# A change to a kernel

A Trainium2 kernel in raw Bass. Each change is traced through the code before it is run; then its result is given, and at the end why.

## The inputs

The reference program's inputs, by name, type and shape:

~~~text
L0_attn_resid: float32 [4, 512, 512]
L0_attn_Wq: float32 [512, 512]
L0_attn_Wk: float32 [512, 128]
L0_attn_Wv: float32 [512, 128]
L0_attn_Wo: float32 [512, 512]
L0_ffn_W_gate: float32 [1376, 512]
L0_ffn_W_up: float32 [1376, 512]
L0_ffn_W_down: float32 [512, 1376]
~~~

## The kernel

This version passes the check below. Parts that the changes do not touch are left out, as marked.

~~~python
from contextlib import ExitStack
import concourse.bass as bass
from concourse import mybir
F32 = mybir.dt.float32
F32R = mybir.dt.float32r
BF16 = mybir.dt.bfloat16
AXIS = mybir.AxisListType
ALU = mybir.AluOpType
ACT = mybir.ActivationFunctionType
P = 128
B, T, D = 4, 512, 512
NKV, GROUP, DH = 8, 4, 16
F = 1376
TT, KC = T // P, D // P
QT = D // P
KVW = NKV * DH
FT = -(-F // P)
FW = [min(P, F - P * f) for f in range(FT)]
FIRST = (D + 2 * KVW) // (2 * P)
SCALE = float(DH) ** -0.5
EPS = 1e-5
MASKED = -1.0e30
LOWEST = -3.0e38
CHUNK_N = [T - P * c for c in range(TT)]
CHUNK_AT = [sum(CHUNK_N[:c]) for c in range(TT + 1)]
HEADS_OF = [T // n for n in CHUNK_N]
# ... lines 27 to 35 stand in the diff
ROWS_M = ROWS + 2
RING = 6
DMA = 16
N_ROPE = 1 + QT
HALF = DH // 2
PAIR_HEADS = P // HALF
PV_AT = {(1, 1): (-1, (2, 3)), (3, 3): (0, (0, 1))}
# ... lines 43 to 46 left out
def pieces_at(units):
    at, done = {}, {}
    for place, (kind, k, first) in enumerate(units):
        steps = [gap(first + n) for n in range(1 if kind in "TU" else 4)]
        for piece in range(4):
            at.setdefault(steps[min(piece, len(steps) - 1)], []).append((place, kind, k, piece))
        done[steps[-1]] = (place, kind, k)
    return at, done
QKV_UNITS = [("R", 0, 0), ("R", 1, 5), ("R", 2, 10), ("R", 3, 15), ("R", 4, 20), ("V", 0, 25), ("U", 0, 30)]
NEXT_T = [("T", 0, 32), ("T", 1, 34), ("T", 2, 36), ("T", 3, 38)]
LAST_UNITS = [("W", 0, 10), ("W", 1, 15), ("W", 2, 20), ("W", 3, 25), ("T", 0, 33), ("T", 1, 35), ("T", 2, 37),
# ... lines 58 to 66 stand in the diff
REST_STEP = (3, PAIR_AT[0] + 4, PAIR_AT[0] + 7, PAIR_AT[1] + 4, PAIR_AT[1] + 7)
PRE_REST = (3, 6, 8)
PRE_STEPS = PAIR_STEPS
LO_SLOT = {7: 0, 14: 1, 15: 2, 22: 3, 25: 4}
NEXT_XT = {26: 0, 27: 1, 29: 2, 31: 3}
LAST_XT = {26: 0, 28: 1, 29: 2, 30: 3}
LAST_O = {26: 5, 30: 6}
# ... lines 74 to 79 left out
                19: [(1, 3)]}
O_LOAD = {9: [(2, 0)], 10: [(2, 1)], 11: [(2, 2), (2, 3)], 13: [(3, 0)], 14: [(3, 1)], 15: [(3, 2), (3, 3)]}
W_DONE = 10
STATS_AFTER, MEAN_AFTER, NORMAL_AFTER = 1, 2, 3
FFN_LOAD, FFN_HI, FFN_LO = (2, 3, 6, 7), 19, 25
def masked_by_max(n, heads):
    return heads == 1 and n >= 2
def positive(count):
    return not isinstance(count, int) or count > 0
def last_in_bank(k):
    if k >= S_BANKS:
# ... lines 91 to 99 stand in the diff
    def __init__(self, nc, ctx):
        def sb(name, shape, dt=F32):
            return ctx.enter_context(nc.sbuf_tensor(name, shape, dt))
        def sem(name):
            return ctx.enter_context(nc.semaphore(name))
        sb("front", [P, 96])
        self.wo = [sb(f"wo_{p}", [P, KC, D], F32R) for p in ("hi", "lo")]
# ... lines 107 to 134 left out
def load_o_chunk(sp, d, to, b, t, c):
    o = d["o"][b].rearrange("g (j s w) t -> s (g j) w t", j=GROUP, s=2)[0]
    heads, at = slice(P // DH * c, P // DH * (c + 1)), slice(P * t, P * (t + 1))
    sp.dma_start(to.o_in[:, t % 2, c], o[heads, :, at]).then_inc(to.o_loaded[t % 2], DMA)
    sp.dma_start(to.inverse[:, t % 2, c], d["inverse"][b, heads, at].unsqueeze(1).broadcast_to(
# ... lines 140 to 146 left out
def ctx_high(act, to, b, t, parts):
    act.wait_ge(to.ctx_scaled, TT * b + t + 1)
    act.copy(parts[0][:], to.o_in[:, t % 2]).then_inc(to.ctx_hi_ready, 1)
# ... lines 150 to 168 left out
def row_sums(d, b):
    return d["o"][b].rearrange("g (j s w) (k t) -> s w (g j) k t", j=GROUP, s=2, k=TT)[1, 0]
def row_inverses(d, b):
    return d["inverse"][b].rearrange("h (k t) -> (h k) t", k=TT)
def phase_1(nc, d, to):
    with ExitStack() as ctx:
        def sb(name, shape, dt=F32):
            return ctx.enter_context(nc.sbuf_tensor(name, shape, dt))
        def psum(name, shape):
            return ctx.enter_context(nc.psum_tensor(name, shape, F32))
        def sem(name):
            return ctx.enter_context(nc.semaphore(name))
        ident = to.ident
        mask_q = sb("mask_q", [P, GROUP, P], BF16)
# ... lines 183 to 196 left out
        v_next = sb("v_next", [P, TT, KVW])
        v_ones = sb("v_ones", [P, TT, NKV, 2 * DH])
        q_rows = [sb(f"q_rows{r}", [ROWS_M, GROUP, T], BF16) for r in range(RING)]
        k_rows = [sb(f"k_rows{r}", [ROWS_M, T], BF16) for r in range(RING)]
        probs = sb("probs", [P, 2, GROUP, CHUNK_AT[TT]])
        o_sb = sb("o_sb", [P, 2, T])
# ... lines 203 to 210 stand in the diff
        rstd = sb("rstd", [P, TT])
        carrier = sb("carrier", [P, 2, TT])
        w_raw = probs[:].rearrange("p r j t -> p (r j t)")[:, 0:KC * (D + 2 * KVW)].rearrange("p (c n) -> p c n", c=KC)
        ps_s = psum("ps_s", [P, S_BANKS, T])
        ps_t = psum("ps_t", [P, S_BANKS, T])
        ps_o = psum("ps_o", [P, T])
        ps_d = psum("ps_d", [P, T])
        def dense_bank(unit):
            if isinstance(unit, int) and unit < PRE_DENSE and unit % PRE_BANKS:
                return ps_t[:, unit % PRE_BANKS - 1]
            return ps_d[:]
# ... lines 222 to 235 left out
        dense_ready = sem("dense_ready")
        dense_evacuated = sem("dense_evacuated")
# ... lines 238 to 241 left out
        r_top_ready = sem("r_top_ready")
        r_lo_ready = sem("r_lo_ready")
        r_stored = [sem(f"r_stored{k}") for k in range(N_ROPE)]
        v_ready = sem("v_ready")
        rows_staged = [sem(f"rows_staged{r}") for r in range(RING)]
        scores_ready = sem("scores_ready")
# ... lines 248 to 253 stand in the diff
        probs_masked = sem("probs_masked")
        pv_done = sem("pv_done")
        o_evacuated = sem("o_evacuated")
        wo_loaded = sem("wo_loaded")
        wo_hi_ready = sem("wo_hi_ready")
        wo_split = sem("wo_split")
# ... lines 260 to 265 left out
        LAST_UNIT0 = UNIT0[B - 1]
        R_STORE = (2 * PARTS * DMA,) + (PARTS * DMA,) * QT
        ROW_DMAS = 2 * PARTS * DMA
        def o_tile(b, g):
            if isinstance(b, int) and b == B - 1 and g == NKV - 1:
# ... lines 271 to 276 left out
        def r_unit(b, k):
            return UNIT0[b - 1] + k if b else KC + k
# ... lines 279 to 299 left out
        def _(sp):
# ... lines 301 to 304 left out
            for at, name, width in ((D, "wk", KVW), (0, "wq", D), (D + KVW, "wv", KVW)):
                sp.dma_start(w_raw[:, :, at:at + width],
                             d[name].rearrange("(c p) n -> p c n", p=P)).then_inc(w_loaded[name], DMA)
            sp.dma_start(cos[:], d["cos"]).then_inc(tables_loaded, DMA)
            sp.dma_start(sin[:], d["sin"]).then_inc(tables_loaded, DMA)
            sp.dma_start(d["wo_raw"], d["wo"]).then_inc(raw_copied, DMA)
            def copy_raw(n):
                name = ("wg", "wu", "wd")[n // 4]
                rows = d[name].shape[0] // 4
                at = slice(rows * (n % 4), rows * (n % 4 + 1))
# ... lines 315 to 321 stand in the diff
                    sp.wait_ge(r_stored[1 + g // 2], R_STORE[1] * (b + 1))
                    sp.wait_ge(r_stored[2 + g // 2], R_STORE[1] * (b + 1))
                r = n % RING
                heads = d["q_parts"][b, GROUP * g:GROUP * (g + 1)]
                at = 0
                for part in range(PARTS):
                    times = PARTS - part
                    rows = slice(at, at + DH * times)
                    if "k" in tiles:
                        sp.dma_start(k_rows[r][rows], d["k_parts"][b, g, part].unsqueeze(0).broadcast_to(
                            [times, DH, T])).then_inc(rows_staged[r], DMA)
                    if "q" in tiles:
                        sp.dma_start(q_rows[r][rows], heads[:, 0:times].rearrange("j p w t -> (p w) j t")
# ... lines 335 to 345 stand in the diff
                to_dram = d["o"][b, g] if g >= 0 else d["o"][b - 1, NKV - 1]
                sp.dma_start(to_dram, o_tile(b, g)).then_inc(to.last_o_stored if last else o_stored[g % 2], DMA)
            def load_sums(b):
                for stored in o_stored:
                    sp.wait_ge(stored, DMA * NKV // 2 * (b + 1))
                sp.dma_start(sums[:], row_sums(d, b)).then_inc(sums_loaded, DMA)
# ... lines 352 to 366 left out
            def prepare_batch_0(slot):
                if slot in FFN_LOAD:
                    c = FFN_LOAD.index(slot)
                    if c == 0:
                        sp.wait_ge(dense_ready, LAST_UNIT0)
                    for at, name in ((0, "wg_raw"), (FIRST * P, "wu_raw")):
                        sp.dma_start(w_lo[:, c, at:at + FIRST * P].bitcast(F32),
# ... lines 374 to 378 left out
                if slot == W_DONE + 1 + TT * t and 0 <= t < TT - 2:
                    sp.wait_ge(dense_evacuated, w_unit(t) + 1)
                    load_residual(sp, d, to, 0, t + 2)
            def iteration(b, has_next):
                for slot in range(TT * NKV):
                    g, i = slot // TT, slot % TT
                    n = NKV * b + g
# ... lines 386 to 393 left out
                    if i == 0 and n + 3 < GROUPS:
                        stage_rows((n + 3) // NKV, (n + 3) % NKV, n + 3)
                    if i == 1 and n + 1 < GROUPS:
# ... lines 397 to 409 left out
                if not has_next:
                    store_o(b, NKV - 1)
            sp.wait_ge(rows_cleared, RING)
# ... lines 413 to 424 left out
            for r, stored in enumerate(o_stored):
                sp.wait_ge(stored, DMA * (NKV // 2 * B - r))
            for k, stored in enumerate(r_stored):
# ... lines 428 to 430 left out
        def _(pool):
# ... lines 432 to 435 left out
            pool.memset(ident_b[:], 0.0)
# ... lines 437 to 439 left out
            for tile in (ident, ident_b):
# ... lines 441 to 445 left out
            nc.gpsimd.affine_select(out=mask_q[:], in_=mask_q[:], compare_op=ALU.is_ge, fill=MASKED, base=0,
                                    pattern=[[0, GROUP], [-1, P]], channel_multiplier=1).then_inc(consts_ready, 1)
            pool.wait_ge(consts_ready, 1)
            def layernorm_scale(b, tiles=slice(0, TT)):
# ... lines 450 to 467 left out
            def rotate_keys(b, s):
                r = rot[:, 0, 0]
                if s == 0:
                    rot_free(b, 0)
                    pool.wait_ge(dense_evacuated, r_unit(b, 0) + 1)
# ... lines 473 to 479 left out
            def rotate_pair(b, pair, s):
                k, at = 1 + 2 * pair, PAIR_AT[pair]
                first, second = rot[:, k % 2, 0], rot[:, (k + 1) % 2, 0]
                if s == 0:
                    rot_free(b, k)
                    pool.wait_ge(dense_evacuated, r_unit(b, k) + 1)
                    rope_op(b, at, first, raw[:, 0], cos[:], ALU.mult)
                elif s == 1:
                    rot_free(b, k + 1)
                    rope_op(b, at + 1, second, raw[:, 0], sin[:], ALU.mult)
                elif s == 2:
                    pool.wait_ge(dense_evacuated, r_unit(b, k + 1) + 1)
                    rope_op(b, at + 2, turned[:], raw[:, 1], sin[:], ALU.mult)
                elif s == 3:
                    rope_op(b, at + 3, first, first, turned[:], ALU.subtract)
                elif s == 4:
                    rest_op(b, at + 4, k)
                elif s == 5:
                    rope_op(b, at + 5, turned[:], raw[:, 1], cos[:], ALU.mult)
                elif s == 6:
                    rope_op(b, at + 6, second, second, turned[:], ALU.add)
                else:
                    rest_op(b, at + 7, k + 1)
# ... lines 503 to 507 left out
            layernorm_scale(0, slice(0, 2))
            pool.wait_ge(rstd_ready, 1)
            layernorm_scale(0, slice(2, 4))
            pool.wait_ge(rstd_ready, 2)
            for r in range(RING // 2, RING):
                pool.memset(k_rows[r][ROWS:ROWS_M], -1.0).then_inc(rows_cleared, 1)
            pool.wait_ge(rows_cleared, RING)
            pool.wait_ge(tables_loaded, 2 * DMA)
            layernorm_scale(1)
            pool.wait_ge(xn_ready, TT * 2)
            for s in range(KEY_STEPS + PAIR_STEPS, KEY_STEPS + 2 * PAIR_STEPS):
# ... lines 519 to 525 stand in the diff
                                        pattern=[[0, GROUP], [1, P]], channel_multiplier=-1).then_inc(probs_masked, 1)
            def iteration(b, has_next):
                for slot in range(TT * NKV):
                    if b + 2 < B and slot == MEAN_SLOT + 1:
                        layernorm_scale(b + 2)
                    t = (slot - W_DONE - MEAN_AFTER) // TT
                    if not has_next and slot == W_DONE + MEAN_AFTER + TT * t and 0 <= t < TT:
# ... lines 533 to 535 left out
                    if has_next:
                        for s, at in enumerate(ROPE_SLOT):
                            if at == slot:
# ... lines 539 to 543 left out
        def _(act):
            def xt_high(unit, kc):
                act.wait_ge(dense_ready, unit + 1)
                nc.scalar.copy(xt_hi[:, kc], dense_bank(unit)).then_inc(xt_hi_ready, 1)
            def keys_turned(unit):
                act.wait_ge(dense_ready, unit + 1)
                nc.scalar.mul(raw[0:P // 2, 1], dense_bank(unit)[P // 2:P], -1.0).then_inc(turned_ready, 1)
                nc.scalar.copy(raw[P // 2:P, 1], dense_bank(unit)[0:P // 2]).then_inc(turned_ready, 1)
            def raw_rows(b, k, unit):
# ... lines 553 to 559 left out
                act.wait_ge(dense_ready, unit + 1)
                act.wait_ge(dense_evacuated, unit)
                nc.scalar.copy(raw[:, max(k - 1, 0) % 2], dense_bank(unit)).then_inc(dense_evacuated, 1)
            def rotated_top(b, k):
# ... lines 564 to 569 left out
                nc.scalar.copy(r_top[:, r], rot[:, r].bitcast(BF16).rearrange("p w (t two) -> p w t two", two=2)[:, :, :, 1]
                               ).then_inc(r_top_ready, 1)
            def v_features(unit):
                act.wait_ge(dense_ready, unit + 1)
                act.wait_ge(dense_evacuated, unit)
                nc.scalar.copy(v_t[:], dense_bank(unit)).then_inc(dense_evacuated, 1)
            def v_evacuate(unit):
                act.wait_ge(dense_ready, unit + 1)
                act.wait_ge(dense_evacuated, unit)
                nc.scalar.copy(v_next[:].rearrange("p t n -> p (t n)"), dense_bank(unit)).then_inc(dense_evacuated, 1)
            def v_place(b, unit):
                act.wait_ge(dense_evacuated, unit + 1)
                nc.scalar.copy(v_ones[:, :, :, 0:DH].rearrange("p t h w -> p (t h) w"),
                               v_next[:].rearrange("p t (h w) -> p (t h) w", w=DH)).then_inc(v_ready, 1)
            def max_high(n):
# ... lines 585 to 602 stand in the diff
                nc.scalar.activation(
                    probs[:, g % 2, heads * u:heads * (u + 1), CHUNK_AT[c]:CHUNK_AT[c + 1]],
                    ps_t[:, pos % S_BANKS, 0:heads * CHUNK_N[c]].rearrange("p (j t) -> p j t", j=heads),
                    ACT.Exp, scale=SCALE).then_inc(exp_done, 1)
            def o_evacuate(b, g):
                act.wait_ge(pv_done, NKV * b + g + 1)
                if positive(NKV // 2 * b + g // 2):
                    act.wait_ge(o_stored[g % 2], DMA * (NKV // 2 * b + g // 2))
                nc.scalar.copy(o_tile(b, g), ps_o[:]).then_inc(o_evacuated, 1)
            def first_ctx_high(t):
                if t >= 2:
                    act.wait_ge(dense_ready, w_unit(t - 2) + 1)
                ctx_high(act, to, 0, t, first_ctx(t))
            def dense_read(b, place, kind, k):
                unit = UNIT0[b] + place
# ... lines 618 to 620 left out
                    raw_rows(b + 1, k, unit)
                elif kind == "V":
                    v_features(unit)
                elif kind == "U":
                    v_evacuate(unit)
            def iteration(b, has_next):
                done = pieces_at(UNITS_IN[b])[1]
# ... lines 628 to 635 stand in the diff
                            v_place(b, UNIT0[b - 1] + 6 if b else KC + N_ROPE + 1)
                    for u in range(GROUP // HEADS_OF[i]):
                        exponential(b, g, i, u)
                        if i == 0 and u == 0 and n + 1 < GROUPS:
                            max_high(n + 1)
                        for j in range(HEADS_OF[i] * u, HEADS_OF[i] * (u + 1)):
                            if (slot, j) in done:
# ... lines 643 to 647 left out
                    if not has_next and WO_HI <= slot < WO_HI + KC:
                        c = slot - WO_HI
                        act.wait_ge(wo_loaded, KC * DMA)
                        nc.scalar.copy(to.wo[0][:, c], to.wo[1][:, c].bitcast(F32)).then_inc(wo_hi_ready, 1)
                    if not has_next and FFN_HI <= slot < FFN_HI + KC:
                        c = slot - FFN_HI
                        act.wait_ge(ffn_loaded, 2 * KC * DMA)
                        nc.scalar.copy(w_hi[:, c], w_lo[:, c].bitcast(F32)).then_inc(ffn_hi_ready, 1)
            act.wait_ge(w_loaded["wk"], DMA)
            nc.scalar.copy(w_hi[:, :, D:D + KVW], w_raw[:, :, D:D + KVW]).then_inc(w_hi_ready, 1)
# ... lines 658 to 660 left out
            for c in range(KC):
                nc.scalar.copy(w_hi[:, c, 0:D], w_raw[:, c, 0:D]).then_inc(w_hi_ready, 1)
            act.wait_ge(w_loaded["wv"], DMA)
            nc.scalar.copy(w_hi[:, :, D + KVW:], w_raw[:, :, D + KVW:]).then_inc(w_hi_ready, 1)
# ... lines 665 to 672 left out
            v_evacuate(KC + N_ROPE + 1)
            act.wait_ge(consts_ready, 1)
            v_place(0, KC + N_ROPE + 1)
            for kc in range(KC):
                xt_high(KC + N_ROPE + 2 + kc, kc)
            rotated_top(0, 3)
# ... lines 679 to 685 stand in the diff
        @block.vector
        def _(dve):
            swap = [(p + DH // 2) % DH + DH * (p // DH) for p in range(32)]
            def layernorm_stats(b, t):
                dve.wait_ge(x_loaded[t], DMA * (b + 1))
                nc.vector.bn_stats(stats[:, t], x_in[:, t]).then_inc(ln_stats, 1)
# ... lines 692 to 699 left out
            def xt_low(b, kc, unit):
                dve.wait_ge(xt_hi_ready, KC * b + kc + 1)
                nc.vector.tensor_tensor(xt_lo[:, kc], dense_bank(unit), xt_hi[:, kc].bitcast(F32),
                                        ALU.subtract).then_inc(dense_evacuated, 1)
            def rotated_low(b, k):
                r = k % 2
                rest_done(dve, b, k)
                if k >= 2:
                    dve.wait_ge(r_stored[k - 2], R_STORE[k - 2] * (b + 1))
                elif b:
                    dve.wait_ge(r_stored[N_ROPE - 1 - k], R_STORE[1] * b)
                nc.vector.tensor_tensor(r_low[:, r], rot[:, r, 1], top_bits(rot[:, r, 1]), ALU.subtract
                                        ).then_inc(r_lo_ready, 1)
            def row_max(n, g, i, between=()):
                heads, width = HEADS_OF[i], CHUNK_N[i]
                for u in range(GROUP // heads):
                    at = GROUP * (TT - 1 - i) + heads * u
                    dve.wait_ge(scores_ready, BANKS_OF * n + BANK_AT[i] + u + 1)
                    bank = ps_s[:, (BANK_AT[i] + u) % S_BANKS, 0:heads * width]
                    if masked_by_max(n, heads):
                        nc.vector.tensor_tensor_reduce(out=bank, in0=bank, in1=mask_row[:, T - width:T], scale=1.0,
                                                       scalar=LOWEST, op0=ALU.add, op1=ALU.max,
                                                       accum_out=m_raw[:, g % 2, at:at + 1]).then_inc(max_done, 1)
                    else:
                        nc.vector.tensor_reduce(out=m_raw[:, g % 2, at:at + heads], op=ALU.max, axis=AXIS.X,
                                                in_=bank.rearrange("p (j t) -> p j t", j=heads)).then_inc(max_done, 1)
                    if u < len(between):
                        between[u]()
            def max_low(n):
# ... lines 729 to 734 stand in the diff
                    dve.wait_ge(inverse_stored, DMA * b)
                nc.vector.reciprocal(sums[:], sums[:]).then_inc(inverse_ready, 1)
            def split_wo(c):
                dve.wait_ge(wo_hi_ready, c + 1)
                nc.vector.tensor_tensor(to.wo[1][:, c], to.wo[1][:, c].bitcast(F32), to.wo[0][:, c].bitcast(F32),
                                        ALU.subtract).then_inc(wo_split, 1)
# ... lines 741 to 743 left out
            def first_residual(t):
                dve.wait_ge(dense_ready, w_unit(t) + 1)
                add_residual(dve, to, 0, t, ps_d[:], x_in).then_inc(dense_evacuated, 1)
            def first_statistics(t):
                dve.wait_ge(dense_evacuated, w_unit(t) + 1)
# ... lines 749 to 754 left out
            def last_xt(kc):
                unit = LAST_UNIT0 + TT + kc
                dve.wait_ge(dense_ready, unit + 1)
                nc.vector.tensor_copy(xt_hi[:, kc], dense_bank(unit)).then_inc(xt_hi_ready, 1)
                xt_low(B, kc, unit)
            def last_output(g):
                dve.wait_ge(pv_done, NKV * (B - 1) + g + 1)
                if g < NKV - 1:
                    dve.wait_ge(o_stored[g % 2], DMA * (NKV // 2 * (B - 1) + g // 2))
                nc.vector.tensor_copy(o_tile(B - 1, g), ps_o[:]).then_inc(o_evacuated, 1)
            def next_work(b, slot):
                work = []
                if slot in LO_SLOT:
                    work.append(lambda: rotated_low(b + 1, LO_SLOT[slot]))
                if b + 2 < B:
# ... lines 770 to 775 left out
                    if slot in NEXT_XT:
                        work.append(lambda: xt_low(b + 2, NEXT_XT[slot], UNIT0[b] + len(QKV_UNITS) + NEXT_XT[slot]))
# ... lines 778 to 796 left out
            def iteration(b, has_next):
                for slot in range(TT * NKV):
                    g, i = slot // TT, slot % TT
                    n = NKV * b + g
                    others = next_work(b, slot) if has_next else batch_0_work(slot)
                    if positive(b) and slot == INVERSE_SLOT:
# ... lines 803 to 808 stand in the diff
                    for work in others:
                        work()
            def split_w(n, lo, raw, hi):
                dve.wait_ge(w_hi_ready, n)
                nc.vector.tensor_tensor(lo, raw, hi.bitcast(F32), ALU.subtract).then_inc(w_split, 1)
            def first_keys():
                dve.wait_ge(turned_ready, 2)
                nc.vector.tensor_tensor(rot[:, 0, 0], dense_bank(KC), cos[:], ALU.mult).then_inc(dense_evacuated, 1)
# ... lines 817 to 823 left out
            def first_pair():
                first, second, a, b = rot[:, 1, 0], rot[:, 0, 0], dense_bank(KC + 1), dense_bank(KC + 2)
                dve.wait_ge(dense_ready, KC + 2)
# ... lines 827 to 829 left out
                dve.wait_ge(dense_ready, KC + 3)
# ... lines 831 to 834 left out
                dve.wait_ge(r_lo_ready, 1)
                nc.vector.tensor_tensor(second, a, sin[:], ALU.mult).then_inc(dense_evacuated, 1)
                first_rest(1)
                nc.vector.tensor_tensor(turned[:], b, cos[:], ALU.mult).then_inc(dense_evacuated, 1)
                rotated_low(0, 1)
                dve.wait_ge(dense_evacuated, KC + 3)
# ... lines 841 to 847 stand in the diff
                for t in tiles:
                    layernorm_stats(0, t)
                layernorm_mean(0, tiles)
            for t in range(TT):
                layernorm_apply(0, t)
            split_w(1, w_lo[:, :, D:D + KVW], w_raw[:, :, D:D + KVW], w_hi[:, :, D:D + KVW])
            for kc in range(KC):
# ... lines 855 to 860 left out
            rotated_low(0, 0)
# ... lines 862 to 864 left out
            layernorm_mean(1)
            for t in range(TT):
                layernorm_apply(1, t)
            for kc in range(KC):
                xt_low(1, kc, KC + N_ROPE + 2 + kc)
            row_max(0, 0, 0)
# ... lines 871 to 877 stand in the diff
                iteration(b, b < B - 1)
            last_output(NKV - 1)
        @block.tensor
        def _(pe):
            PRODUCTS = ((0, 0), (0, 1), (1, 0))
            W, X = (w_hi, w_lo), (xt_hi, xt_lo)
            def bank_free(unit, piece):
                read = unit - PRE_BANKS + 1 if isinstance(unit, int) and unit < PRE_DENSE else unit
                if piece == 0 and positive(read):
                    pe.wait_ge(dense_evacuated, read)
            def transposed_x(b, kc, unit, t):
                if t == 0:
                    pe.wait_ge(xn_ready, TT * (b + 1))
                bank_free(unit, t)
                mm = nc.tensor.transpose(dense_bank(unit)[:, P * t:P * (t + 1)], xn[:, t, P * kc:P * (kc + 1)], ident[:])
                if t == TT - 1:
                    mm.then_inc(dense_ready, 1)
            def project(kind, k, unit, c):
                at = D + KVW if kind == "V" else D if k == 0 else P * (k - 1)
                if kind == "R" and k == 0 and (c == 0 or unit == KC):
                    pe.wait_ge(dense_evacuated, c + 1 if unit == KC else unit)
                bank_free(unit, c)
                for n, (w, x) in enumerate(PRODUCTS):
                    mm = nc.tensor.matmul(dense_bank(unit), W[w][:, c, at:at + P], X[x][:, c, :], start=(c == 0 and n == 0),
                                          stop=(c == KC - 1 and n == 2))
                if c == KC - 1:
                    mm.then_inc(dense_ready, 1)
            def transposed_v(unit, t):
                if t == 0:
                    pe.wait_ge(dense_evacuated, unit)
                bank_free(unit, t)
                mm = nc.tensor.transpose(dense_bank(unit)[:, KVW * t:KVW * (t + 1)], v_t[:, P * t:P * (t + 1)],
                                         ident[0:KVW, 0:KVW])
                if t == TT - 1:
                    mm.then_inc(dense_ready, 1)
            def first_out(t, unit, c):
# ... lines 914 to 916 left out
                bank_free(unit, c)
                for n, (x, w) in enumerate(PRODUCTS):
                    mm = nc.tensor.matmul(ps_d[:], first_ctx(t)[x][:, c, :], to.wo[w][:, c, :],
                                          start=(c == 0 and n == 0), stop=(c == KC - 1 and n == 2))
                if c == KC - 1:
                    mm.then_inc(dense_ready, 1)
# ... lines 923 to 929 left out
                else:
                    project(kind, k, unit, piece)
            def scores(b, g, i, j):
                n = NKV * b + g
                r, q = n % RING, TT - 1 - i
                heads, width = HEADS_OF[i], CHUNK_N[i]
                u, place = j // heads, j % heads
                if i == 0 and j == 0:
                    pe.wait_ge(rows_staged[r], ROW_DMAS * (n // RING + 1))
                before = BANKS_OF * n + last_in_bank(BANK_AT[i] + u) + 1
                if place == 0 and positive(before):
                    pe.wait_ge(max_done, before)
                bank = ps_s[:, (BANK_AT[i] + u) % S_BANKS, 0:heads * width].rearrange("p (j t) -> p j t", j=heads)
                mm = nc.tensor.matmul(bank[:, place], q_rows[r][0:ROWS, j, P * q:P * (q + 1)], k_rows[r][0:ROWS, 0:width],
                                      start=(place == 0), stop=masked_by_max(n, heads))
                if masked_by_max(n, heads):
                    mm.then_inc(scores_ready, 1)
# ... lines 947 to 962 stand in the diff
                heads, width = HEADS_OF[c], CHUNK_N[c]
# ... lines 964 to 972 stand in the diff
                                 k_rows[r][:, P * c:P * (c + 1)], q_rows[r][:, heads * u:heads * (u + 1), P * c:T],
                                 start=True, stop=True).then_inc(scores_t_ready, 1)
            def weighted_v(b, g, c):
                n = NKV * b + g
                pe.wait_ge(probs_masked, TT * n + c + 1)
                if c == 0:
                    if positive(n):
                        pe.wait_ge(o_evacuated, n)
                    if g == 0:
                        pe.wait_ge(v_ready, b + 1)
                for j in range(GROUP):
                    mm = nc.tensor.matmul(ps_o[32 * j:32 * j + 2 * DH, P * c:T], v_ones[:, c, g % NKV, :],
# ... lines 985 to 988 left out
            def iteration(b, has_next):
                pieces = pieces_at(UNITS_IN[b])[0]
                for slot in range(TT * NKV):
                    g, i = slot // TT, slot % TT
                    n = NKV * b + g
                    for j in range(GROUP):
                        scores_t(b, g, i, j)
                        if n + 2 < GROUPS:
                            scores((n + 2) // NKV, (n + 2) % NKV, i, j)
                        if (i, j) in PV_AT:
                            after, chunks = PV_AT[i, j]
                            for c in chunks if n + after >= 0 else ():
# ... lines 1001 to 1008 stand in the diff
            pe.wait_ge(consts_ready, 1)
            split_for = {KC: 1, KC + 1: KC + 1, KC + N_ROPE: KC + 2}
            for t in range(TT):
                pe.wait_ge(xn_ready, t + 1)
                for kc in range(KC):
                    mm = nc.tensor.transpose(dense_bank(kc)[:, P * t:P * (t + 1)], xn[:, t, P * kc:P * (kc + 1)], ident[:])
                    if t == TT - 1:
                        mm.then_inc(dense_ready, 1)
            for unit in range(KC, PRE_DENSE):
                kind, k, of = ("R", unit - KC, 0) if unit < KC + N_ROPE else (
                    "V", 0, 0) if unit == KC + N_ROPE else ("U", 0, 0) if unit == KC + N_ROPE + 1 else (
                    "T", unit - KC - N_ROPE - 2, 1)
                if unit in split_for:
                    pe.wait_ge(w_split, split_for[unit])
                for piece in range(4):
                    dense(of, kind, k, unit, piece)
            for n in range(2):
# ... lines 1026 to 1033 stand in the diff
def ring_units(has_next):
    units = []
    for f in range(FT):
        units += [("gate", f), ("up", f)]
        if has_next and 0 <= f - WO_SLOT < TT:
            units.append(("wo", f - WO_SLOT))
    if has_next:
        units += [("T", kc) for kc in range(KC)]
    return {u: n for n, u in enumerate(units)}
BANKS = 4
# ... lines 1044 to 1046 left out
def phase_2(nc, d, to):
    with ExitStack() as ctx:
        def sb(name, shape, dt=F32):
            return ctx.enter_context(nc.sbuf_tensor(name, shape, dt))
        def sem(name):
            return ctx.enter_context(nc.semaphore(name))
# ... lines 1053 to 1060 left out
        bank = [ctx.enter_context(nc.psum_tensor(f"bank{k}", [P, T], F32)) for k in range(BANKS)]
# ... lines 1062 to 1085 left out
        def ffn_tile(w, f):
            at = KC * P * (f - FIRST)
            return w[:, at:at + KC * FW[f]].rearrange("p (c n) -> p c n", c=KC)
# ... lines 1089 to 1162 left out
        def _(act):
            def split_ffn_hi(f):
                act.wait_ge(ffn_loaded[f], DMA * (splits(f + 1) - splits(f)))
                m = FW[f]
                for w in (wg, wu) if f >= FIRST else ():
                    nc.scalar.copy(ffn_tile(w[0], f), ffn_tile(w[1], f).bitcast(F32)).then_inc(ffn_hi_ready, 1)
                nc.scalar.copy(wd[0][0:m, f], wd[1][0:m, f].bitcast(F32)).then_inc(ffn_hi_ready, 1)
# ... lines 1170 to 1174 left out
            def xt_hi(b, kc, units):
                act.wait_ge(xt_done, KC * (b - 1) + kc + 1)
                nc.scalar.copy(xt[0][:, kc], bank[units["T", kc] % BANKS][:]).then_inc(xt_hi_ready, 1)
            def iteration(b, has_next):
                units = RING_FULL if has_next else RING_LAST
                first = isinstance(b, int) and b == 0
                for f in range(FT):
# ... lines 1182 to 1185 left out
                    nc.scalar.activation(h[0:m, r], bank[units["gate", f] % BANKS][0:m, :], ACT.Silu
# ... lines 1187 to 1190 left out
                    nc.scalar.copy(h_parts[0][0:m, r], h[0:m, r]).then_inc(h_hi_ready, 1)
# ... lines 1192 to 1205 left out
        def _(dve):
            def split_ffn_lo(f):
                m = FW[f]
                for k, w in enumerate((wg, wu) if f >= FIRST else ()):
# ... lines 1210 to 1215 left out
            def residual(b, t, units):
                n = TT * (b - 1) + t
                dve.wait_ge(wo_done, n + 1)
                add_residual(dve, to, b, t, bank[units["wo", t] % BANKS][:], xn).then_inc(x1_ready, 1)
# ... lines 1220 to 1224 left out
            def xt_lo(b, kc, units):
                k = units["T", kc] % BANKS
                dve.wait_ge(xt_hi_ready, KC * (b - 1) + kc + 1)
                nc.vector.tensor_tensor(xt[1][:, kc], bank[k][:], xt[0][:, kc].bitcast(F32),
                                        ALU.subtract).then_inc(xt_ready, 1)
            def iteration(b, has_next):
                units = RING_FULL if has_next else RING_LAST
                first = isinstance(b, int) and b == 0
                for f in range(FT):
# ... lines 1234 to 1240 left out
                    nc.vector.tensor_tensor(h[0:m, r], h[0:m, r], bank[units["up", f] % BANKS][0:m, :],
# ... lines 1242 to 1275 left out
        def _(pe):
            PRODUCTS = ((0, 0), (0, 1), (1, 0))
            def three_products(out, weights, moving, chunks):
                for c in range(chunks):
                    for n, (w, m) in enumerate(PRODUCTS):
# ... lines 1281 to 1300 left out
            def project_out(b, t, units, at):
                unit = units["wo", t]
                pe.wait_ge(to.ctx_lo_ready, TT * b + t + 1)
                wait_bank(unit, units, at)
                three_products(bank[unit % BANKS][:], lambda w, c: ctx_t[w][:, c, :], lambda m, c: wo[m][:, c, :],
                               KC).then_inc(wo_done, 1)
            def transposed_x(b, kc, units, at):
                unit = units["T", kc]
                pe.wait_ge(xn_ready, TT * b)
                wait_bank(unit, units, at)
                for t in range(TT):
                    mm = nc.tensor.transpose(bank[unit % BANKS][:, P * t:P * (t + 1)],
                                             xn[:, t, P * kc:P * (kc + 1)], to.ident[:])
                mm.then_inc(xt_done, 1)
            def down(b, f):
# ... lines 1316 to 1321 left out
                for t in range(TT):
                    for k, (w, p) in enumerate(PRODUCTS):
# ... lines 1324 to 1327 left out
            def iteration(b, has_next):
# ... lines 1329 to 1332 left out
                for f in range(FT):
# ... lines 1334 to 1336 left out
                    for name, weights, ready in (("gate", gate_weights, gate_ready), ("up", up_weights, up_ready)):
                        unit = units[name, f]
                        wait_bank(unit, units, b)
                        three_products(bank[unit % BANKS][0:m, :], lambda q, c: weights(q, c, f),
                                       lambda q, c: xt[q][:, c, :], KC).then_inc(ready, 1)
# ... lines 1342 to 1358 left out
def rope_tables():
# ... lines 1360 to 1362 left out
    at = np.arange(0, DH, 2, dtype=f) / f(DH)
    freq = f(1.0 / (2.0 * np.pi)) * np.power(f(theta), -at)
# ... lines 1365 to 1371 left out
    heads = P // HALF
    return np.tile(cos, (heads, 1)).astype(f), np.tile(sin, (heads, 1)).astype(f)
def kernel(L0_attn_resid, L0_attn_Wq, L0_attn_Wk, L0_attn_Wv, L0_attn_Wo, L0_ffn_W_gate, L0_ffn_W_up,
# ... lines 1375 to 1381 left out
    wk = np.asarray(L0_attn_Wk).reshape(D, NKV, 2, HALF).transpose(0, 2, 1, 3).reshape(D, KVW)
# ... lines 1383 to 1390 left out
    for name, shape in (("q_parts", (B, D // DH, PARTS, DH, T)), ("k_parts", (B, NKV, PARTS, DH, T))):
        d[name] = nc.dram_tensor(f"scratch_{name}", shape, BF16, kind="Internal").ap()
    for name, shape in (("o", (B, NKV, P, T)), ("inverse", (B, NKV * GROUP, T)), ("x1", (B, T, D)),
# ... lines 1394 to 1399 left out
~~~

## The check

Each version is built for the chip and then run in the instruction-level simulator with its race detector on. The run must end, and the outputs must be finite and agree with the reference within bounds. A version can fail by a data race, a semaphore race, a deadlock, NaN or inf, wrong values, a read of memory that it has not written, or a refusal by the build. The simulator fills memory that was never written with NaN and refuses most reads of bytes that still belong to an earlier tile. The race detector takes semaphore waits and drains, with what follows from them, as order. Queue order serves between TensorE's matmuls and transposes, except in the row-tile case below; on another engine it does not order a compute instruction's write after an earlier compute instruction's read, whatever the distance. It also counts as data races, when nothing orders them, two engines on one PSUM bank and 32-partition quadrant, reads included; two matmuls from different row tiles of one tiling mode into one bank and quadrant; and two Pool instructions in which different Q7 cores both read or both write the same 16 partitions, the cores being counted from each operand's start partition. A wait on an engine's compute instruction covers its earlier compute instructions. Most reads of SBUF or PSUM bytes last written under another tensor's name are refused, padding included.

## Change 1, to the kernel above

~~~diff
--- before.py
+++ after.py
@@ -27,9 +27,8 @@
 BANK_AT = [sum(GROUP // h for h in HEADS_OF[:i]) for i in range(TT + 1)]
 BANKS_OF = BANK_AT[TT]
 S_BANKS = 3
-MAX_POS = BANK_AT[1]
-T_AT = [at + (c > 0) for c, at in enumerate(BANK_AT)]
-T_BANKS_OF = BANKS_OF + 1
+BLOCK = 32
+BLOCKS = P // BLOCK
 GROUPS = B * NKV
 PARTS = 3
 ROWS = DH * PARTS * (PARTS + 1) // 2
@@ -58,9 +57,8 @@
               ("T", 3, 39)]
 UNITS_IN = [QKV_UNITS + NEXT_T] * (B - 2) + [QKV_UNITS, LAST_UNITS]
 PRE_DENSE = KC + N_ROPE + 2 + KC
-PRE_UNITS = PRE_DENSE + 1
 PRE_BANKS = 1 + S_BANKS
-UNIT0 = [PRE_UNITS + sum(len(u) for u in UNITS_IN[:b]) for b in range(B)]
+UNIT0 = [PRE_DENSE + sum(len(u) for u in UNITS_IN[:b]) for b in range(B)]
 ROPE_SLOT = [3, 4, 5, 6, 7, 8, 11, 11, 12, 12, 13, 14, 16, 17, 19, 20, 21, 22, 23, 24]
 KEY_STEPS, PAIR_STEPS = 4, 8
 PAIR_AT = (KEY_STEPS, KEY_STEPS + PAIR_STEPS)
@@ -91,9 +89,9 @@
         return k - S_BANKS
     return max(n for n in range(BANKS_OF) if n % S_BANKS == k) - BANKS_OF
 def t_count(n, pos):
-    return T_BANKS_OF * n + pos + 1 - (n == GROUPS - 1 and pos >= MAX_POS)
+    return BANKS_OF * n + pos + 1
 def t_before(n, pos):
-    return t_count(n, pos - S_BANKS) if pos >= S_BANKS else t_count(n - 1, pos + T_BANKS_OF - S_BANKS) if n else 0
+    return t_count(n, pos - S_BANKS) if pos >= S_BANKS else t_count(n - 1, pos + BANKS_OF - S_BANKS) if n else 0
 def rope_step(b, s):
     return PRE_STEPS + (KEY_STEPS + 2 * PAIR_STEPS) * (b - 1) + s + 1
 class Handover:
@@ -203,8 +201,8 @@
         sums = sb("sums", [P, P])
         ident_b = sb("ident_b", [P, P], BF16)
         m_raw = sb("m_raw", [P, 2, TT * GROUP])
-        m_parts = sb("m_parts", [P, 2, P // (GROUP * TT), GROUP, TT], BF16)
-        m_t = [sb(f"m_t{r}", [2 * GROUP * TT, P], BF16) for r in range(2)]
+        m_parts = sb("m_parts", [P, 2, 2, GROUP, TT], BF16)
+        m_t = [sb(f"m_t{r}", [P, BLOCK], BF16) for r in range(2)]
         stats = sb("stats", [P, TT, 6])
         mean_var = sb("mean_var", [P, TT, 2])
         var_eps = sb("var_eps", [P, TT])
@@ -248,6 +246,7 @@
         max_done = sem("max_done")
         m_hi_ready = sem("m_hi_ready")
         m_split = sem("m_split")
+        max_turned = sem("max_turned")
         m_staged = [sem(f"m_staged{r}") for r in range(2)]
         scores_t_ready = sem("scores_t_ready")
         exp_done = sem("exp_done")
@@ -315,7 +314,7 @@
                 sp.dma_start(d[name + "_raw"][at], d[name][at]).then_inc(raw_copied, DMA)
             def stage_rows(b, g, n, tiles=("k", "q")):
                 if n >= RING:
-                    sp.wait_ge(scores_t_ready, t_count(n - RING, T_BANKS_OF - 1))
+                    sp.wait_ge(scores_t_ready, t_count(n - RING, BANKS_OF - 1))
                 if "k" in tiles and g == 0:
                     sp.wait_ge(r_stored[0], R_STORE[0] * (b + 1))
                 if "q" in tiles and g % 4 == 0:
@@ -335,11 +334,10 @@
                                      ).then_inc(rows_staged[r], DMA)
                     at += DH * times
             def stage_max(n):
-                if n == 0:
-                    sp.wait_ge(dense_evacuated, PRE_UNITS)
-                else:
-                    sp.wait_ge(exp_done, t_count(n - 1, MAX_POS))
-                sp.dma_start(q_rows[n % RING][ROWS:ROWS_M], m_t[n % 2][:]).then_inc(m_staged[n % 2], DMA)
+                sp.wait_ge(max_turned, n + 1)
+                rows = q_rows[n % RING][ROWS:ROWS_M].rearrange("w j (q k t) -> w (j q) k t", q=TT, k=BLOCKS)
+                for k in range(BLOCKS):
+                    sp.dma_start(rows[:, :, k], m_t[n % 2][BLOCK * k:BLOCK * (k + 1)]).then_inc(m_staged[n % 2], DMA)
             def store_o(b, g):
                 sp.wait_ge(o_evacuated, NKV * b + g + 1)
                 last = isinstance(b, int) and b == B - 1 and g == NKV - 1
@@ -519,7 +517,7 @@
                 rotate(0, s)
             def mask_probs(b, g, c):
                 n = NKV * b + g
-                pool.wait_ge(exp_done, t_count(n, T_AT[c] + GROUP // HEADS_OF[c] - 1))
+                pool.wait_ge(exp_done, t_count(n, BANK_AT[c] + GROUP // HEADS_OF[c] - 1))
                 nc.gpsimd.tensor_tensor(carrier[:, g % 2, c:c + 1], half[:, 0:1], half[:, 0:1], ALU.add)
                 diagonal = probs[:, g % 2, :, CHUNK_AT[c]:CHUNK_AT[c] + P]
                 nc.gpsimd.affine_select(out=diagonal, in_=diagonal, compare_op=ALU.is_ge, fill=0.0, base=0,
@@ -585,18 +583,8 @@
                 act.wait_ge(max_done, BANKS_OF * (n + 1))
                 nc.scalar.copy(m_parts[:, n % 2, 0], m_raw[:, n % 2, :].rearrange("p (q j) -> p j q", j=GROUP)
                                ).then_inc(m_hi_ready, 1)
-            def max_evacuate(n):
-                rows = slice(0, 2 * GROUP * TT)
-                if n >= 2:
-                    act.wait_ge(m_staged[n % 2], DMA * (n // 2))
-                if n == 0:
-                    act.wait_ge(dense_ready, PRE_UNITS)
-                    nc.scalar.copy(m_t[0][:], ps_d[rows, 0:P]).then_inc(dense_evacuated, 1)
-                else:
-                    act.wait_ge(scores_t_ready, t_count(n - 1, MAX_POS))
-                    nc.scalar.copy(m_t[n % 2][:], ps_t[rows, MAX_POS % S_BANKS, 0:P]).then_inc(exp_done, 1)
             def exponential(b, g, c, u):
-                heads, n, pos = HEADS_OF[c], NKV * b + g, T_AT[c] + u
+                heads, n, pos = HEADS_OF[c], NKV * b + g, BANK_AT[c] + u
                 if c == 0 and u == 0 and n >= 2:
                     act.wait_ge(pv_done, n - 1)
                 act.wait_ge(scores_t_ready, t_count(n, pos))
@@ -628,8 +616,6 @@
                 for slot in range(TT * NKV):
                     g, i = slot // TT, slot % TT
                     n = NKV * b + g
-                    if i == 1 and n + 1 < GROUPS:
-                        max_evacuate(n + 1)
                     if i == PV_EVACUATE and n >= 1 and (has_next or slot not in LAST_O):
                         o_evacuate(b, g - 1)
                         if g == 0:
@@ -679,7 +665,6 @@
             store_rotated(act, 0, 3)
             rotated_top(0, 4)
             max_high(0)
-            max_evacuate(0)
             store_rotated(act, 0, 4)
             for b in range(B):
                 iteration(b, b < B - 1)
@@ -729,6 +714,12 @@
                 dve.wait_ge(m_hi_ready, n + 1)
                 nc.vector.tensor_tensor(m_parts[:, n % 2, 1], m_raw[:, n % 2, :].rearrange("p (q j) -> p j q", j=GROUP),
                                         m_parts[:, n % 2, 0], ALU.subtract).then_inc(m_split, 1)
+            def turn_max(n):
+                dve.wait_ge(m_split, n + 1)
+                if n >= 2:
+                    dve.wait_ge(m_staged[n % 2], BLOCKS * DMA * (n // 2))
+                nc.vector.transpose(m_t[n % 2][:], m_parts[:, n % 2].rearrange("p w j q -> p (w j q)")
+                                    ).then_inc(max_turned, 1)
             def invert_sums(b):
                 dve.wait_ge(sums_loaded, DMA * (b + 1))
                 if positive(b):
@@ -803,6 +794,8 @@
                         others.append(lambda: invert_sums(b - 1))
                     if i == 0 and n + 1 < GROUPS:
                         others[0:0] = [lambda: None, lambda: max_low(n + 1)]
+                    if i == 1 and n + 1 < GROUPS:
+                        others.insert(0, lambda: turn_max(n + 1))
                     if n + 2 < GROUPS:
                         row_max(n + 2, g, i, others)
                         others = others[GROUP // HEADS_OF[i]:]
@@ -841,7 +834,6 @@
                 nc.vector.tensor_tensor(second, second, turned[:], ALU.add).then_inc(pre_rope, 1)
                 first_rest(2)
                 rotated_low(0, 2)
-            nc.vector.memset(m_parts[:, :, 2:], 0.0)
             for r in range(RING // 2):
                 nc.vector.memset(k_rows[r][ROWS:ROWS_M], -1.0).then_inc(rows_cleared, 1)
             for tiles in ((0, 1), (2, 3)):
@@ -871,7 +863,7 @@
             row_max(0, 0, 1, [lambda: None, lambda: rotated_low(0, 3)])
             row_max(0, 0, 2)
             row_max(0, 0, 3)
-            row_max(1, 1, 0, [lambda: max_low(0), lambda: None, lambda: rotated_low(0, 4)])
+            row_max(1, 1, 0, [lambda: max_low(0), lambda: turn_max(0), lambda: rotated_low(0, 4)])
             for i in range(1, TT):
                 row_max(1, 1, i)
             for b in range(B):
@@ -947,16 +939,6 @@
                 elif place == heads - 1:
                     nc.tensor.matmul(bank[:, :, P * q:width], ident_b[:], mask_q[:, 0:heads, :], start=False, stop=True
                                      ).then_inc(scores_ready, 1)
-            def transposed_max(n):
-                pe.wait_ge(m_split, n + 1)
-                if n == 0:
-                    bank_free(PRE_UNITS - 1, 0)
-                    to, ready = ps_d[:], dense_ready
-                else:
-                    pe.wait_ge(exp_done, t_before(n - 1, MAX_POS))
-                    to, ready = ps_t[:, MAX_POS % S_BANKS], scores_t_ready
-                nc.tensor.matmul(to[:, 0:P], m_parts[:, n % 2].rearrange("p w j q -> p (w j q)"),
-                                 ident_b[:], start=True, stop=True).then_inc(ready, 1)
             def scores_t(b, g, c, j):
                 n = NKV * b + g
                 r = n % RING
@@ -964,9 +946,11 @@
                 if (j + 1) % heads:
                     return
                 u = j // heads
-                pos = T_AT[c] + u
+                pos = BANK_AT[c] + u
+                if n == 0 and c == 0 and j == 0:
+                    pe.wait_ge(dense_evacuated, PRE_DENSE)
                 if c == 0 and j == 0:
-                    pe.wait_ge(m_staged[n % 2], DMA * (n // 2 + 1))
+                    pe.wait_ge(m_staged[n % 2], BLOCKS * DMA * (n // 2 + 1))
                 if t_before(n, pos):
                     pe.wait_ge(exp_done, t_before(n, pos))
                 nc.tensor.matmul(ps_t[:, pos % S_BANKS, 0:heads * width],
@@ -1001,8 +985,6 @@
                                 weighted_v(b, g + after, c)
                         for place, kind, k, piece in pieces.get((slot, j), ()):
                             dense(b + 2 if has_next and kind == "T" else b + 1, kind, k, UNIT0[b] + place, piece)
-                        if (i, j) == (0, GROUP - 1) and n + 1 < GROUPS:
-                            transposed_max(n + 1)
                 if not has_next:
                     for c in (2, 3):
                         weighted_v(b, NKV - 1, c)
@@ -1026,8 +1008,6 @@
                 for i in range(TT):
                     for j in range(GROUP):
                         scores(0, n, i, j)
-                    if (n, i) == (1, 0):
-                        transposed_max(0)
             for b in range(B):
                 iteration(b, b < B - 1)
 WO_SLOT = 3
~~~

### Trace

1. Hunks in order.
- Constants: `MAX_POS`, `T_AT`, `T_BANKS_OF` go; `BLOCK = 32`, `BLOCKS = 4` arrive.
- `PRE_UNITS` goes; `UNIT0` starts at `PRE_DENSE`.
- `t_count` and `t_before` now use `BANKS_OF`. These govern `scores_t_ready`, `exp_done` and the three banks of `ps_t`.
- `m_parts` shrinks to `[P, 2, 2, GROUP, TT]`; each `m_t[r]` becomes `[P, BLOCK]`.
- New semaphore `max_turned`.
- `stage_rows` has a new count; `stage_max` issues four DMAs onto `m_staged[n % 2]`.
- `mask_probs` and `exponential` index by `BANK_AT`.
- ACT's `max_evacuate` and its two call sites go.
- DVE gains `turn_max`, called at i == 1 and once in the prelude; the memset of `m_parts` goes.
- PE's `transposed_max` goes; `scores_t` uses `BANK_AT`, a first wait on `PRE_DENSE`, and `BLOCKS * DMA`.

2. Numbers. `CHUNK_N` = 512, 384, 256, 128, so `HEADS_OF` = 1, 1, 2, 4. Banks per chunk are 4, 4, 2, 1; `BANK_AT` = 0, 4, 8, 10, 11 and `BANKS_OF` = 11. The old `T_BANKS_OF` was 12.

3. Is the new transpose right in value? `turn_max` reads `[128, 32]` and writes `[128, 32]`. The Trainium skill's vector engine page says that the DVE transposes 32×32 blocks independently, so `m_t[32k + c, t] = m_parts[32k + t, c]`, c being (w j q). The destination is `"w j (q k t) -> w (j q) k t"`: j steps 512 and q steps 128 with q = 4, so (j q) merges. Slice k gives [2, 16, 32] against a source of [32, 32], in the same order of elements. Query 128q + 32k + t gets its own maximum. The layout holds, and both operands are bf16 in SBUF.

4. Are all bytes written before they are read? `max_high` writes part 0 and `max_low` part 1, which is now all of `m_parts`; the memset of `2:` has nothing left to cover. The transpose writes all 128 rows of `m_t`. Covered.

5. Is `m_parts` safe from reuse? `max_high(n+2)` waits for `max_done` at 11(n+3), which comes from DVE `row_max(n+2)`, issued in group n. `turn_max(n)` was issued in group n-1, so that wait covers it. `max_low(n+2)` follows through `m_hi_ready`. Ordered.

6. Is `m_t` safe, and does `m_staged` mix increments? `turn_max(n)` waits for `64 * (n // 2)`: n = 2 needs 64, the four DMAs of n = 0; n = 31 needs 960. The DMAs of n+2 start only after `max_turned` n+3, hence after all of n's. PE waits for 64 × (n // 2 + 1), a full total. Four DMAs share one semaphore, yet only the complete sum is awaited. Nothing wrong here.

7. Does the prelude progress? PE issues `scores` for n = 0 and 1; DVE runs `max_low(0)` after u = 0 of `row_max(1, 1, 0)`, then `turn_max(0)` after u = 1. ACT's `max_high(0)` waits for `max_done` 11, already issued by DVE. `stage_max(0)` then waits for `max_turned` 1. No cycle appears. The dense count drops by one together with `PRE_UNITS` (now `PRE_DENSE` = 15), and unit 15 waits for 15 evacuations. That closes.

8. Does each `ps_t` bank get freed before PE overwrites it? PE writes `ps_t[:, pos % S_BANKS, ...]` after `exp_done >= t_before(n, pos)`; ACT reads the same bank and then increments `exp_done`. Within a group, n = 0, pos = 3: bank 0, wait `t_count(0, 0)` = 1, which is the read of pos 0. Pos 10: bank 1, wait `t_count(0, 7)` = 8, covering pos 7, also bank 1. Good inside a group.

9. Across groups, pos restarts at 0. Group 0 ends with pos 8 in bank 2, pos 9 in bank 0, pos 10 in bank 1. For n = 1, pos = 0 the bank is 0, and `t_before(1, 0)` = `t_count(0, 0 + 11 - 3)` = `t_count(0, 8)` = 9. Nine exps are pos 0 to 8. The last user of bank 0 is pos 9, the tenth. For pos = 1, bank 1, the wait is `t_count(0, 9)` = 10, but the last user is pos 10, the eleventh. For pos = 2 the wait is 11, and bank 2 was last used by pos 8, so that one is safe. With 12 banks per group the subtraction landed on the same bank; 11 is not a multiple of 3. `last_in_bank` makes this very correction for `ps_s`; `t_before` does not.

10. Could another PE wait supply the missing order before n = 1, pos 1? The wait on `m_staged` leads back to `turn_max(1)`, issued at i = 1 of group 0, and to `max_high(1)`, issued after the first exp of group 0; neither follows exp 9 or 10. `weighted_v` at (3, 3) of group 0 takes chunks 0 and 1, so `probs_masked` reaches only exp pos 7. Chunks 2 and 3 come at (1, 1) of group 1, after these writes. `scores` waits on `max_done`, a DVE count whose DVE waits do not reach the late exps in the printed lines.

11. Dense waits remain. The body of `gap` is left out, so a dense evacuation by ACT could by chance stand between at some boundary. For pos 1 it would have to come after the last exp of a group, and be awaited by PE by j = 1 of the next. There are 31 such boundaries, and each batch has 11 or 15 units, many evacuated by DVE. They cannot cover all.

12. A middle trip, n = 17, pos 1: the wait is 11·17 - 1 = 186, whereas ACT's read of group 16, pos 10 brings the count to 187. The same shortfall stands. On the last, n = 31, pos 0 waits for 339 and needs 340.

13. What does it amount to? PE writes bank 0 or 1 over all partitions while ACT's read of that bank is unordered. The PSUM page names TensorE write against ScalarE read on one bank and quadrant as a collision, and the old scores could be overwritten before the exp. The detector counts it as a data race whatever the timing. The remaining edits look sound. Wrong values would be only a later consequence; the forecast is a data race on `ps_t` at a group boundary, most likely group 0 to group 1.

Verdict before the run: it fails with a data race (chance of passing: 3 in 100).

### Result

The version failed with a data race.

~~~text
PsumBankConflict: PSUM bank conflict (core 0): PE WRITE(ps_t) and the earlier Activation READ(ps_t) both use PSUM bank 3, partitions 0-31, and nothing orders them: the earlier instruction is Activation instruction #50 and engine PE is only synchronized with Activation instructions through #46.
Prior Instruction I-1482 : ACT Activation wait:S[scores_t_ready]>=10 out=[dt.float32@probs_set+3456:[[10240, 128], [1280, 2], [1, 256]]] in=[dt.float32@ps_t_set:[[1536, 128], [1, 512]], 0, 0.25, 0] func=ActivationFunctionType.Exp  update:S[exp_done]++1
Current Instruction I-3977 :  PE Matmult wait:S[exp_done]>=9 out=[dt.float32@ps_t_set:[[1536, 128], [1, 512]]] in=[dt.bfloat16@q_rows1_set:[[2048, 98], [1, 512]], dt.bfloat16@k_rows1_set:[[512, 98], [1, 128]]] start_tensor_calc=True stop_tensor_calc=True tile_size=(128, 128) tile_position=(0, 0)  update:S[scores_t_ready]++1
~~~

## Trying a fix

Step 9 found it. PE's `exp_done` >= 9 is `t_before(1, 0)`; the Activation read, which waits for `scores_t_ready` >= 10, is group 0, pos 9, in the same bank. The count must follow the restarting bank index, as `last_in_bank` does for `ps_s`.

~~~diff
--- before.py
+++ after.py
@@ -92,5 +92,5 @@
     return BANKS_OF * n + pos + 1
 def t_before(n, pos):
-    return t_count(n, pos - S_BANKS) if pos >= S_BANKS else t_count(n - 1, pos + BANKS_OF - S_BANKS) if n else 0
+    return max(t_count(n, last_in_bank(pos)), 0)
 def rope_step(b, s):
     return PRE_STEPS + (KEY_STEPS + 2 * PAIR_STEPS) * (b - 1) + s + 1
~~~

For n = 1 the waits at pos 0, 1 and 2 become 10, 11 and 9, the last reads of banks 0, 1 and 2; later positions keep their counts, and group 0 starts without a wait. Those exponentials themselves wait only for scores that PE issued earlier, and no cycle appears. The risk is a second race, likely in left-out lines, where the removed `max_evacuate` or `transposed_max` had supplied order. Chance of passing: 85 in 100.

The patched version passed the check.

The pass shows that with `max(t_count(n, last_in_bank(pos)), 0)` every reuse of `ps_t` that the check followed is ordered; the patched version was not run on a chip. The patch cures the fault. At pos 1 of each group after the first, PE now waits for the previous group's last exp. "group 0 starts without a wait" holds for `exp_done` alone: PE waits there for `PRE_DENSE` and `m_staged`. The guess about left-out lines was not borne out.

## Why change 1 failed

The rule: a write into a rotating PSUM bank has to wait for the last read of that same bank. Going back `S_BANKS` places finds that read only while the bank index runs on evenly, and `pos % S_BANKS` restarts at each group. Before the change a group took 12 places, a multiple of 3, so three places back was the same bank.

A chip can be harmed: the Trainium skill's PSUM page lists a TensorE write against a ScalarE read in one bank and quadrant as a collision, and the scores could be overwritten before the read. The deciding rule comes from the code's arithmetic and that page.

The trace in hindsight. Step 9 decided it, giving the wait of 9 against a needed 10 at n = 1, pos 0. Step 12's counts recompute: 186 against 187, and 339 against 340.

One step is false. Step 11 says "each batch has 11 or 15 units"; `UNITS_IN` holds 11, 11, 7 and 8. Its point, that dense waits cannot cover all 31 boundaries, was drawn from those figures; the true total of 37 units does not prove it by count alone, and the body of `gap` is left out. One uncovered boundary is enough for the fault. The failing run settles the doubt for pos 0 of group 1 and stopped there, so it shows nothing of pos 1 or of the other boundaries; the patched version corrects the counts at all of them.

To carry over. When a change alters how many places a group takes in a rotating set of PSUM banks, check that the count divides by the number of banks, or that the wait names the last use of the same bank, whether the index restarts at each group or runs on across groups; recompute the wait at the first places of the second group.
